# A change to a kernel

A Trainium2 kernel in Tile for eight cores. Each change is traced through the code before it is run; then its result is given, and at the end why.

## The inputs

From the reference program:

~~~python
kernel_name = 'mk_flamingo_gated_d1_seqx_r4_5069a5'
~~~

The reference program's inputs, by name, type and shape, before any split over the cores:

~~~text
x: bfloat16 [8, 512, 256]
ctx_1024: bfloat16 [8, 512, 256]
g_xattn: bfloat16 [1]
g_ffn: bfloat16 [1]
L0_xattn_Wq: bfloat16 [256, 256]
L0_xattn_Wkv: bfloat16 [32, 256]
L0_xattn_Wc: bfloat16 [256, 256]
L0_ffn_gate_w: bfloat16 [256, 8]
L0_ffn_w1: bfloat16 [8, 256, 1024]
L0_ffn_b1: bfloat16 [8, 1024]
L0_ffn_w2: bfloat16 [8, 1024, 256]
L0_ffn_b2: bfloat16 [8, 256]
~~~

## The kernel

This version passes the check below.

~~~python
import concourse.bass as bass
import concourse.tile as tile
from concourse import mybir
F32 = mybir.dt.float32
BF = mybir.dt.bfloat16
U32 = mybir.dt.uint32
AF = mybir.ActivationFunctionType
OP = mybir.AluOpType
AX = mybir.AxisListType
CAP = 112
EPS = 1e-5
BANKS = {"L": 3, "S": 2, "O": 2, "V": 1}
def input_shard_spec():
    b = ("core_a", "core_b", "hbm")
    return {"x": (b, None, None), "ctx_1024": (b, None, None)}
def kernel(tc, ins, outs):
    nc = tc.nc
    out = outs[0]
    V, A, G, T, S = nc.vector, nc.scalar, nc.gpsimd, nc.tensor, nc.sync
    with (
        tc.sbuf_pool(name="cst", bufs=1) as cst,
        tc.sbuf_pool(name="wts", bufs=1) as wts,
        tc.sbuf_pool(name="act", bufs=1) as act,
        tc.sbuf_pool(name="wrk", bufs=3) as wrk,
        tc.psum_pool(name="ps", bufs=1) as ps,
        tc.manual_schedule(),
    ):
        def sb(shape, dt, name, pool=act, **k):
            return pool.tile(shape, dt, name=name, **k)
        def pt(tag, shape, dt=F32, name=None):
            return ps.tile(shape, dt, name=name or ("p" + tag), tag=tag, bufs=BANKS[tag])
        x_sb = sb([128, 4, 256], BF, "x_sb")
        c_sb = sb([128, 4, 256], BF, "c_sb")
        wq = sb([128, 2, 256], BF, "wq")
        wkv = sb([32, 256], BF, "wkv")
        wc = sb([128, 2, 256], BF, "wc")
        gw = sb([128, 2, 8], BF, "gw")
        b1r = sb([64, 128], BF, "b1r")
        b2 = sb([8, 256], BF, "b2")
        gg = sb([128, 2], BF, "gg")
        tg = sb([128, 2], F32, "tg")
        tmp1 = sb([128, 1], F32, "tmp1")
        V.memset(tmp1[:], 0.0)
        cin = ins["ctx_1024"][0].rearrange("(p t) d -> p t d", t=4)
        S.dma_start(out=c_sb[:, 0:2, :], in_=cin[:, 0:2, :])
        A.dma_start(out=c_sb[:, 2:4, :], in_=cin[:, 2:4, :])
        S.dma_start(out=wq[:], in_=ins["L0_xattn_Wq"].rearrange("(k p) d -> p k d", p=128))
        A.dma_start(out=x_sb[:], in_=ins["x"][0].rearrange("(p t) d -> p t d", t=4))
        A.activation(tmp1[:], tmp1[:], AF.Exp)
        S.dma_start(out=wkv[:], in_=ins["L0_xattn_Wkv"][:, :])
        S.dma_start(out=wc[:], in_=ins["L0_xattn_Wc"].rearrange("(k p) d -> p k d", p=128))
        S.dma_start(out=gg[:, 0:1], in_=ins["g_xattn"][None, :].to_broadcast([128, 1]))
        S.dma_start(out=gg[:, 1:2], in_=ins["g_ffn"][None, :].to_broadcast([128, 1]))
        S.dma_start(out=gw[:], in_=ins["L0_ffn_gate_w"].rearrange("(k p) e -> p k e", p=128))
        S.dma_start(out=b1r[:], in_=ins["L0_ffn_b1"].rearrange("e (f p) -> (e f) p", p=128))
        S.dma_start(out=b2[:], in_=ins["L0_ffn_b2"][:, :])
        w1s, w2s = [], []
        for e in range(8):
            w1 = sb([128, 2, 1024], BF, f"w1_{e}", wts)
            w2 = sb([128, 8, 256], BF, f"w2_{e}", wts)
            S.dma_start(out=w1[:], in_=ins["L0_ffn_w1"][e].rearrange("(k p) f -> p k f", p=128))
            S.dma_start(out=w2[:], in_=ins["L0_ffn_w2"][e].rearrange("(f p) d -> p f d", p=128))
            w1s.append(w1)
            w2s.append(w2)
        onesf = sb([128, 128], F32, "onesf", cst)
        ident = sb([128, 128], BF, "ident", cst)
        tri0 = sb([128, 128], BF, "tri0", cst)
        tri = sb([128, 128], BF, "tri", cst)
        onesb = sb([128, 128], BF, "onesb", cst)
        mean = sb([128, 128], BF, "mean", cst)
        V.memset(onesb[:], 1.0)
        V.memset(onesf[:], 1.0)
        V.memset(mean[:], 1.0 / 256)
        G.affine_select(out=ident[:], in_=onesb[:], compare_op=OP.is_equal, fill=0.0, base=0,
                        pattern=[[-1, 128]], channel_multiplier=1)
        G.affine_select(out=tri0[:], in_=onesb[:], compare_op=OP.is_gt, fill=0.0, base=0,
                        pattern=[[1, 128]], channel_multiplier=-1)
        G.affine_select(out=tri[:], in_=tri0[:], compare_op=OP.not_equal, fill=-256.0, base=0,
                        pattern=[[-1, 128]], channel_multiplier=1)
        iota = sb([128, 256], BF, "iota", cst)
        G.iota(iota[:, 0:192], pattern=[[1, 192]], base=-256, channel_multiplier=0,
               allow_small_or_imprecise_dtypes=True)
        G.iota(iota[:, 192:256], pattern=[[1, 64]], base=-128, channel_multiplier=0,
               allow_small_or_imprecise_dtypes=True)
        iota8 = sb([128, 2, 2, 8], F32, "iota8", cst)
        G.iota(iota8[:], pattern=[[0, 4], [1, 8]], base=0, channel_multiplier=0,
               allow_small_or_imprecise_dtypes=True)
        hm = sb([128, 8], F32, "hm", cst)
        hmt = sb([128, 8], F32, "hmt", cst)
        G.affine_select(out=hmt[:], in_=onesf[:, 0:8], compare_op=OP.is_ge, fill=0.0, base=0,
                        pattern=[[-16, 8]], channel_multiplier=1)
        G.affine_select(out=hm[:], in_=hmt[:], compare_op=OP.is_ge, fill=0.0, base=15,
                        pattern=[[16, 8]], channel_multiplier=-1)
        nhalf = sb([128, 4], F32, "nhalf", cst)
        G.memset(nhalf[:], -0.5)
        v1 = sb([128, 34], BF, "v1")
        G.memset(v1[:], 0.0)
        idcs = []
        for hf in range(2):
            idc = sb([128, 272], BF, f"idc{hf}")
            G.tensor_copy(idc[:, 0:128], ident[:])
            G.tensor_copy(idc[:, 144:272], ident[:])
            idcs.append(idc)
        def rstd_of(mv, n, name):
            ve = sb([128, n], F32, name + "ve")
            rs = sb([128, n], F32, name + "rs")
            V.tensor_scalar(ve[:], mv[:, :, 1], EPS, None, op0=OP.add)
            G.tensor_tensor(rs[:], ve[:], nhalf[:, 0:n], op=OP.pow)
            return rs
        cT_ps = pt("S", [128, 2, 512], BF)
        for t in range(4):
            for d in range(2):
                T.transpose(cT_ps[:, d, t * 128:(t + 1) * 128], c_sb[:, t, d * 128:(d + 1) * 128], ident[:])
        cT = sb([128, 2, 512], BF, "cT")
        wqc = sb([128, 2, 256], BF, "wqc")
        mvq = sb([128, 2, 2], F32, "mvq")
        for k in range(2):
            st = sb([128, 6], F32, "stq", wrk)
            V.bn_stats(st[:], wq[:, k, :])
            V.bn_aggr(mvq[:, k, :], st[:])
            V.tensor_scalar(wqc[:, k, :], wq[:, k, :], mvq[:, k, 0:1], None, op0=OP.subtract)
            A.copy(cT[:, k, :], cT_ps[:, k, :])
        xr_ps = pt("S", [128, 2, 512], BF)
        for t in range(4):
            for d in range(2):
                T.transpose(xr_ps[:, d, t * 128:(t + 1) * 128], x_sb[:, t, d * 128:(d + 1) * 128], ident[:])
        xr = sb([128, 2, 512], BF, "xr")
        for d in range(2):
            V.tensor_copy(xr[:, d, :], xr_ps[:, d, :])
        gk = sb([128, 2, 512], BF, "gk")
        g_ps = [pt("O", [128, 512]) for m in range(2)]
        mv1 = sb([128, 4, 2], F32, "mv1")
        def stats1(t):
            st = sb([128, 6], F32, "st1", wrk)
            V.bn_stats(st[:], x_sb[:, t, :])
            V.bn_aggr(mv1[:, t, :], st[:])
        for m in range(2):
            for k in range(2):
                T.matmul(g_ps[m][:], lhsT=wqc[:, k, m * 128:(m + 1) * 128], rhs=cT[:, k, :], start=(k == 0), stop=(k == 1))
        A.copy(gk[:, 0, :], g_ps[0][:])
        stats1(0)
        V.tensor_copy(gk[:, 1, :], g_ps[1][:])
        nmx = sb([128, 4], F32, "nmx")
        ssum = sb([128, 4], F32, "ssum")
        sgn = sb([128, 4, 512], BF, "sgn")
        ties = sb([128, 4], F32, "ties")
        rw = sb([128, 4], BF, "rw")
        scs = [pt("L", [128, 512], name="sc") for t in range(3)] + [pt("V", [128, 512], name="sc")]
        def score(t, k):
            T.matmul(scs[t][:], lhsT=xr[:, k, t * 128:(t + 1) * 128], rhs=gk[:, k, :], start=(k == 0), stop=(k == 1))
        def sign(t):
            V.tensor_reduce(nmx[:, t:t + 1], scs[t][:], axis=AX.X, op=OP.max, negate=True)
            A.activation(sgn[:, t, :], scs[t][:], AF.Sign, bias=nmx[:, t:t + 1], accum_out=ssum[:, t:t + 1])
        def tie(ts):
            V.tensor_scalar(ties[:, ts], ssum[:, ts], 512.0, None, op0=OP.add)
            with nc.allow_low_precision("0/1 row weights"):
                V.reciprocal(rw[:, ts], ties[:, ts])
        score(0, 0)
        score(1, 0)
        stats1(1)
        for t in (0, 1):
            score(t, 1)
            sign(t)
            stats1(2 + t)
        for t in (2, 3):
            for k in range(2):
                score(t, k)
            sign(t)
            if t == 2:
                rs1 = rstd_of(mv1, 4, "a")
        wT_ps = pt("S", [128, 2, 256], BF)
        for k in range(2):
            for d in range(2):
                T.transpose(wT_ps[:, d, k * 128:(k + 1) * 128], wq[:, k, d * 128:(d + 1) * 128], ident[:])
        kvT_ps = pt("S", [128, 2, 32], BF)
        for d in range(2):
            T.transpose(kvT_ps[:, d, :], wkv[:, d * 128:(d + 1) * 128], ident[0:32, 0:32])
        wqT = sb([128, 2, 256], BF, "wqT")
        wkvT = sb([128, 2, 144], BF, "wkvT")
        V.tensor_copy(wkvT[:, :, 0:128].rearrange("p k (r i) -> p k r i", r=8),
                      kvT_ps[:, :, None, 0:16].to_broadcast([128, 2, 8, 16]))
        V.tensor_copy(wkvT[:, :, 128:144], kvT_ps[:, :, 16:32])
        tie(slice(0, 3))
        xh = sb([128, 4, 256], BF, "xh")
        def normx(t):
            V.tensor_scalar(xh[:, t, :], x_sb[:, t, :], mv1[:, t, 0:1], rs1[:, t:t + 1],
                            op0=OP.subtract, op1=OP.mult)
        normx(0)
        tie(slice(3, 4))
        normx(1)
        V.tensor_copy(wqT[:], wT_ps[:])
        kp = sb([128, 4, 128], BF, "kp")
        vp = sb([128, 4, 16], F32, "vp")
        kv_pss = []
        for jj in range(2):
            kv_ps = pt("O", [128, 2, 256])
            for j in range(2):
                jb = jj * 2 + j
                for k in range(2):
                    T.matmul(kv_ps[:, j, 0:144], lhsT=cT[:, k, jb * 128:(jb + 1) * 128], rhs=wkvT[:, k, :],
                             start=(j == 0 and k == 0), stop=(j == 1 and k == 1), skip_group_check=True)
            kv_pss.append(kv_ps)
        cn_ps = pt("L", [128, 4])
        for t in range(4):
            T.matmul(cn_ps[:], lhsT=onesb[:], rhs=rw[:, t:t + 1].to_broadcast([128, 4]), start=(t == 0), stop=False,
                     skip_group_check=True)
            for j in range(4):
                T.matmul(cn_ps[:, j:j + 1], lhsT=sgn[:, t, j * 128:(j + 1) * 128], rhs=rw[:, t:t + 1],
                         start=False, stop=(j == 3 and t == 3), skip_group_check=True)
        cnt = sb([128, 4], F32, "cnt")
        mskb = sb([128, 4], BF, "mskb")
        V.tensor_scalar(mskb[:], cn_ps[:], 1e-3, None, op0=OP.is_gt)
        V.tensor_copy(cnt[:], cn_ps[:])
        xT = sb([128, 2, 512], BF, "xT")
        qT = sb([128, 2, 512], BF, "qT")
        xT_ps = pt("S", [128, 2, 512], BF)
        def xtrans(hf):
            for t in (2 * hf, 2 * hf + 1):
                for d in range(2):
                    T.transpose(xT_ps[:, d, t * 128:(t + 1) * 128], xh[:, t, d * 128:(d + 1) * 128], ident[:])
            c = slice(hf * 256, hf * 256 + 256)
            A.copy(xT[:, :, c], xT_ps[:, :, c])
        def qproj(hf):
            c = slice(hf * 256, hf * 256 + 256)
            q_ps = pt("S", [128, 2, 256])
            for m in range(2):
                for k in range(2):
                    T.matmul(q_ps[:, m, :], lhsT=wqT[:, k, m * 128:(m + 1) * 128], rhs=xT[:, k, c],
                             start=(m == 0 and k == 0), stop=(m == 1 and k == 1), skip_group_check=True)
            A.copy(qT[:, :, c], q_ps[:])
        for jj in range(2):
            A.copy(kp[:, jj * 2:jj * 2 + 2, :], kv_pss[jj][:, :, 0:128])
        xtrans(0)
        for jj in range(2):
            A.copy(vp[:, jj * 2:jj * 2 + 2, :], kv_pss[jj][:, :, 128:144])
        rk_ps = pt("L", [128, 4])
        T.matmul(rk_ps[:], lhsT=tri[:], rhs=mskb[:], start=True, stop=False, skip_group_check=True)
        for j in range(1, 4):
            T.matmul(rk_ps[:, j:4], lhsT=onesb[:], rhs=mskb[:, 0:4 - j], start=False, stop=(j == 3), skip_group_check=True)
        rk = sb([128, 4], F32, "rk")
        V.tensor_copy(rk[:], rk_ps[:])
        qproj(0)
        P = sb([128, 4, 256], BF, "P")
        for j in range(4):
            V.tensor_scalar(P[:, j, :], iota[:], rk[:, j:j + 1], None, op0=OP.is_equal)
        kT_ps = pt("L", [128, 192])
        for j in range(4):
            T.matmul(kT_ps[:], lhsT=kp[:, j, :], rhs=P[:, j, 0:192], start=(j == 0), stop=(j == 3))
        kTb = sb([128, 320], BF, "kTb")
        V.tensor_copy(kTb[:, 0:192], kT_ps[:])
        A.copy(kTb[:, 192:320], kT_ps[:, 0:128])
        kst = sb([128, 4, 384], BF, "kst")
        def kmask(r):
            a, b = 2 * r, 2 * r + 1
            V.tensor_scalar(kst[:, r, 0:192], kTb[:, 0:192], hm[:, a:a + 1], None, op0=OP.mult)
            V.tensor_scalar(kst[:, r, 192:384], kTb[:, 128:320], hm[:, b:b + 1], None, op0=OP.mult)
        kmask(0)
        kmask(1)
        vx = sb([128, 4, 17], BF, "vx")
        V.tensor_tensor(vx[:, :, 0:16], vp[:], cnt[:, :, None].to_broadcast([128, 4, 16]), op=OP.mult)
        V.tensor_copy(vx[:, :, 16], cnt[:])
        v0 = sb([128, 17], BF, "v0")
        def values():
            v_ps = pt("S", [128, 2, 17])
            for s in range(2):
                for j in range(4):
                    T.matmul(v_ps[:, s, :], lhsT=P[:, j, s * 128:(s + 1) * 128], rhs=vx[:, j, :],
                             start=(s == 0 and j == 0), stop=(s == 1 and j == 3), skip_group_check=True)
            V.tensor_copy(v0[:], v_ps[:, 0, :])
            V.tensor_copy(v1[0:64, 0:17], v_ps[0:64, 1, :])
            V.tensor_copy(v1[64:128, 17:34], v_ps[64:128, 1, :])
        wcT = sb([128, 2, 256], BF, "wcT")
        b1T = sb([128, 64], F32, "b1T")
        gwc = sb([128, 2, 8], BF, "gwc")
        htg = sb([128, 2], F32, "htg")
        def side():
            A.activation(tg[:], gg[:], AF.Tanh)
            wcT_ps = pt("S", [128, 2, 256], BF)
            for k in range(2):
                for d in range(2):
                    T.transpose(wcT_ps[:, d, k * 128:(k + 1) * 128], wc[:, k, d * 128:(d + 1) * 128], ident[:])
            V.tensor_scalar(wcT[:], wcT_ps[:], tg[:, 0:1], None, op0=OP.mult)
            b1_ps = pt("S", [128, 64], BF)
            T.transpose(b1_ps[:], b1r[:], ident[0:64, 0:64])
            V.tensor_copy(b1T[:], b1_ps[:])
            gm_ps = pt("S", [128, 8])
            for k in range(2):
                T.matmul(gm_ps[:], lhsT=mean[:], rhs=gw[:, k, :], start=(k == 0), stop=(k == 1))
            V.tensor_tensor(gwc[:], gw[:], gm_ps[:, None, :].to_broadcast([128, 2, 8]), op=OP.subtract)
            V.tensor_scalar(htg[:, 0:1], tg[:, 1:2], 0.5, None, op0=OP.mult)
            V.tensor_scalar(htg[:, 1:2], tg[:, 1:2], -0.5, None, op0=OP.mult)
        o_bfs = [sb([128, 2, 256], BF, f"o_bf{hf}") for hf in range(2)]
        oTs = [sb([128, 2, 2, 128], BF, f"oT{hf}") for hf in range(2)]
        opvs = {}
        def qk(hf, m, g):
            q = qT[:, m, hf * 256:(hf + 1) * 256]
            ex = sb([128, 6, 256], BF, "ex", wrk)
            for i in range(2):
                r = 2 * g + i
                lg = pt("L", [128, 2, 256])
                T.matmul(lg[:, 0, :], lhsT=kst[:, r, 128:256], rhs=q, start=True, stop=False, skip_group_check=True)
                T.matmul(lg[:, 1, :], lhsT=kst[:, r, 0:128], rhs=q, start=False, stop=True, skip_group_check=True)
                A.activation(ex[:, 2 * i:2 * i + 2, :], lg[:], AF.Exp, scale=0.25)
            lg = pt("L", [128, 2, 256])
            for i in range(2):
                T.matmul(lg[:, i, :], lhsT=kst[:, 2 * g + i, 256:384], rhs=q, start=(i == 0), stop=(i == 1),
                         skip_group_check=True)
            A.activation(ex[:, 4:6, :], lg[:], AF.Exp, scale=0.25)
            return ex
        def pv(hf, m, g, ex):
            if g == 0:
                opvs[hf, m] = pt("V", [128, 2, 8, 17])
            opv = opvs[hf, m]
            for i in range(2):
                r = 2 * g + i
                for t in range(2):
                    tt = slice(t * 128, (t + 1) * 128)
                    dst = opv[:, t, 2 * r:2 * r + 2, :]
                    T.matmul(dst, lhsT=ex[:, 2 * i, tt], rhs=v1[:], start=(r == 0 and t == 0), stop=False,
                             skip_group_check=True)
                    T.matmul(dst[:, 0, :], lhsT=ex[:, 2 * i + 1, tt], rhs=v0[:], start=False, stop=False,
                             skip_group_check=True)
                    T.matmul(dst[:, 1, :], lhsT=ex[:, 4 + i, tt], rhs=v0[:], start=False, stop=(r == 3 and t == 1),
                             skip_group_check=True)
            if g == 1:
                rec = sb([128, 2, 8], F32, "rec", wrk)
                V.reciprocal(rec[:], opv[:, :, :, 16])
                for t in range(2):
                    V.tensor_tensor(o_bfs[hf][:, t, m * 128:(m + 1) * 128].rearrange("p (h i) -> p h i", h=8),
                                    opv[:, t, :, 0:16], rec[:, t, :, None].to_broadcast([128, 8, 16]), op=OP.mult)
        def otrans(hf, m):
            oT_ps = pt("S", [128, 2, 128], BF)
            for t in range(2):
                T.transpose(oT_ps[:, t, :], o_bfs[hf][:, t, m * 128:(m + 1) * 128], ident[:])
            V.tensor_copy(oTs[hf][:, m], oT_ps[:])
        res = {}
        accs = {}
        def outproj(hf, d):
            if d == 0:
                accs[hf] = pt("O", [128, 2, 256], name=f"acc{hf}")
                for t in range(2):
                    T.matmul(accs[hf][:, t, :], lhsT=ident[:], rhs=x_sb[:, hf * 2 + t, :], start=(t == 0), stop=False,
                             skip_group_check=True)
            for t in range(2):
                T.matmul(accs[hf][:, t, :], lhsT=oTs[hf][:, d, t, :], rhs=wcT[:, d, :], start=False, stop=False,
                         skip_group_check=True)
        def route(hf):
            acc, oT = accs[hf], oTs[hf]
            xw = sb([128, 2, 256], BF, f"xw{hf}")
            V.tensor_copy(xw[:], acc[:])
            yield
            x2T_ps = pt("S", [128, 2, 2, 128], BF)
            for t in range(2):
                for d in range(2):
                    T.transpose(x2T_ps[:, d, t, :], xw[:, t, d * 128:(d + 1) * 128], ident[:])
            mv = sb([128, 2, 2], F32, f"mv{hf}")
            x2T = sb([128, 2, 2, 128], BF, f"x2T{hf}")
            def stats(t):
                st = sb([128, 6], F32, "st2", wrk)
                V.bn_stats(st[:], acc[:, t, :])
                V.bn_aggr(mv[:, t, :], st[:])
            stats(0)
            V.tensor_copy(x2T[:], x2T_ps[:])
            yield
            gl_ps = pt("S", [128, 2, 8])
            for t in range(2):
                for d in range(2):
                    T.matmul(gl_ps[:, t, :], lhsT=x2T[:, d, t, :], rhs=gwc[:, d, :], start=(t == 0 and d == 0),
                             stop=(t == 1 and d == 1), skip_group_check=True)
            stats(1)
            rs = rstd_of(mv, 2, f"b{hf}")
            gl = sb([128, 2, 8], F32, f"gl{hf}")
            V.tensor_copy(gl[:], gl_ps[:])
            mx = sb([128, 2, 8], F32, f"mx{hf}")
            ix = sb([128, 2, 8], U32, f"ix{hf}")
            for t in range(2):
                V.max(mx[:, t, :], gl[:, t, :])
            for t in range(2):
                V.max_index(ix[:, t, :], mx[:, t, :], gl[:, t, :])
            eq = sb([128, 2, 2, 8], BF, f"eq{hf}")
            V.tensor_tensor(eq[:], iota8[:], ix[:, :, 0:2, None].to_broadcast([128, 2, 2, 8]), op=OP.is_equal)
            Mb = sb([128, 2, 8], BF, f"Mb{hf}")
            V.tensor_tensor(Mb[:], eq[:, :, 0], eq[:, :, 1], op=OP.add)
            yield
            pos_ps = pt("S", [128, 2, 8])
            T.matmul(pos_ps[:], lhsT=tri[:], rhs=Mb[:], start=True, stop=False, skip_group_check=True)
            T.matmul(pos_ps[:, 1, :], lhsT=onesb[:], rhs=Mb[:, 0, :], start=False, stop=True, skip_group_check=True)
            x2 = sb([128, 2, 256], BF, f"x2{hf}")
            for t in range(2):
                V.tensor_scalar(x2[:, t, :], xw[:, t, :], mv[:, t, 0:1], rs[:, t:t + 1], op0=OP.subtract, op1=OP.mult)
            pos = sb([128, 2, 8], F32, f"pos{hf}")
            V.tensor_copy(pos[:], pos_ps[:])
            Pall = sb([128, 2, 8, CAP], BF, f"Pall{hf}")
            res[hf] = (acc, x2, Pall, pos)
            onehot(hf * 8)
            yield
            df = sb([128, 2], F32, f"df{hf}")
            V.tensor_tensor(df[:], mx[:, :, 0], mx[:, :, 1], op=OP.subtract)
            V.tensor_tensor(df[:], df[:], rs[:], op=OP.mult)
            th = sb([128, 2], F32, f"th{hf}")
            A.activation(th[:], df[:], AF.Tanh, scale=0.5)
            onehot(hf * 8 + 1)
            yield
            wt = sb([128, 2, 2], F32, f"wt{hf}")
            V.tensor_scalar(wt[:, :, 0], th[:], htg[:, 0:1], htg[:, 0:1], op0=OP.mult, op1=OP.add)
            V.tensor_scalar(wt[:, :, 1], th[:], htg[:, 1:2], htg[:, 0:1], op0=OP.mult, op1=OP.add)
            cw = sb([128, 2, 2, 8], F32, f"cw{hf}")
            V.tensor_tensor(cw[:], eq[:], wt[:, :, :, None].to_broadcast([128, 2, 2, 8]), op=OP.mult)
            cb = idcs[hf][:, 128:144].rearrange("p (t e) -> p t e", t=2)
            V.tensor_tensor(cb, cw[:, :, 0], cw[:, :, 1], op=OP.add)
            yield
            cT2_ps = pt("S", [8, 2, 128], BF)
            for t in range(2):
                T.transpose(cT2_ps[:, t, :], cb[:, t, :], ident[:])
            cT2 = sb([8, 2, 128], BF, f"cT2{hf}")
            V.tensor_copy(cT2[:], cT2_ps[:])
            yield
            for t in range(2):
                T.matmul(acc[:, t, :], lhsT=cT2[:, t, :], rhs=b2[:], start=False, stop=False, skip_group_check=True)
            yield
        xes, hs, pws, ys, wss = {}, {}, {}, {}, {}
        def onehot(i):
            hf, e = divmod(i, 8)
            acc, x2, Pall, pos = res[hf]
            for t in range(2):
                V.tensor_scalar(Pall[:, t, e, :], iota[:, 0:CAP], pos[:, t, e:e + 1], None, op0=OP.is_equal)
        def dispatch(i):
            hf, e = divmod(i, 8)
            acc, x2, Pall, pos = res[hf]
            xe_ps = pt("S", [128, 2, CAP])
            for d in range(2):
                for t in range(2):
                    T.matmul(xe_ps[:, d, :], lhsT=x2[:, t, d * 128:(d + 1) * 128], rhs=Pall[:, t, e, :],
                             start=(d == 0 and t == 0), stop=(d == 1 and t == 1), skip_group_check=True)
            xe = sb([128, 2, CAP], BF, "xe", wrk)
            V.tensor_copy(xe[:], xe_ps[:])
            xes[i] = xe
        def up(i, g):
            e = i % 8
            if g == 0:
                hs[i] = sb([128, 8, CAP], BF, "h", wrk)
            h = hs[i]
            h_ps = pt("L", [128, 4, CAP])
            for f4 in range(4):
                f = g * 4 + f4
                for k in range(2):
                    T.matmul(h_ps[:, f4, :], lhsT=w1s[e][:, k, f * 128:(f + 1) * 128], rhs=xes[i][:, k, :],
                             start=(f4 == 0 and k == 0), stop=(f4 == 3 and k == 1), skip_group_check=True)
            for f4 in range(4):
                f = g * 4 + f4
                A.activation(h[:, f, :], h_ps[:, f4, :], AF.Gelu, bias=b1T[:, e * 8 + f:e * 8 + f + 1])
        def slots(i):
            hf, e = divmod(i, 8)
            Pall, idc = res[hf][2], idcs[hf]
            pT_ps = pt("S", [CAP, 264])
            T.matmul(pT_ps[:, 0:136], lhsT=Pall[:, 0, e, :], rhs=idc[:, 0:136], start=True, stop=False, skip_group_check=True)
            T.matmul(pT_ps[:, 128:264], lhsT=Pall[:, 1, e, :], rhs=idc[:, 136:272], start=False, stop=True, skip_group_check=True)
            pw = sb([CAP, 264], BF, "pw", wrk)
            ws = sb([CAP, 1], F32, "ws", wrk)
            V.tensor_copy(pw[:], pT_ps[:])
            V.tensor_copy(ws[:], pT_ps[:, 128 + e:129 + e])
            pws[i], wss[i] = pw, ws
        def down(i):
            e = i % 8
            y_ps = pt("V", [CAP, 256])
            for f in range(8):
                T.matmul(y_ps[:], lhsT=hs[i][:, f, :], rhs=w2s[e][:, f, :], start=(f == 0), stop=(f == 7))
            y = sb([CAP, 256], BF, "y", wrk)
            V.tensor_scalar(y[:], y_ps[:], wss[i][:, 0:1], None, op0=OP.mult)
            ys[i] = y
        def combine(i):
            hf, e = divmod(i, 8)
            acc = res[hf][0]
            for t in range(2):
                T.matmul(acc[:, t, :], lhsT=pws[i][:, t * 136:t * 136 + 128], rhs=ys[i][:], start=False,
                         stop=(e == 7 and t == 1), skip_group_check=True)
        def finish_half(hf):
            acc = res[hf][0]
            mine = sb([128, 2, 256], BF, f"mine{hf}")
            every = sb([128, 8, 2, 256], BF, f"every{hf}")
            if hf == 0:
                V.tensor_copy(mine[:], acc[:])
            else:
                V.tensor_copy(mine[:, 0, :], acc[:, 0, :])
                A.copy(mine[:, 1, :], acc[:, 1, :])
            with tc.collective(replica_groups=[list(range(8))], shared_outs=[every[:]], sems=1) as cc:
                (recv,) = cc.sems
                inc = cc.remote_dma_broadcast_einops(every[:], mine[:], remote_sem=recv, repeat="R p t d -> S p R t d")
                cc.wait_inc(recv, inc, acquire=[every[:]])
            S.dma_start(out=out.rearrange("b (p t) d -> p b t d", t=4)[:, :, hf * 2:hf * 2 + 2, :], in_=every[:])
        def step(gen, n=1):
            for _ in range(n):
                next(gen, None)
        groups = [(m, g) for m in range(2) for g in range(2)]
        e00 = qk(0, 0, 0)
        values()
        kmask(2)
        kmask(3)
        e01 = qk(0, 0, 1)
        normx(2)
        normx(3)
        pv(0, 0, 0, e00)
        xtrans(1)
        e10 = qk(0, 1, 0)
        pv(0, 0, 1, e01)
        qproj(1)
        side()
        e11 = qk(0, 1, 1)
        pv(0, 1, 0, e10)
        otrans(0, 0)
        outproj(0, 0)
        e00 = qk(1, 0, 0)
        pv(0, 1, 1, e11)
        otrans(0, 1)
        r0, r1 = route(0), route(1)
        e01 = qk(1, 0, 1)
        outproj(0, 1)
        step(r0)
        pv(1, 0, 0, e00)
        step(r0)
        e10 = qk(1, 1, 0)
        step(r0)
        pv(1, 0, 1, e01)
        step(r0)
        e11 = qk(1, 1, 1)
        A.activation(tmp1[:], tmp1[:], AF.Gelu)
        dispatch(0)
        step(r0)
        up(0, 0)
        up(0, 1)
        pv(1, 1, 0, e10)
        otrans(1, 0)
        step(r0)
        dispatch(1)
        step(r0)
        outproj(1, 0)
        slots(0)
        pv(1, 1, 1, e11)
        step(r0)
        for i in range(1, 18):
            if i < 16:
                up(i, 0)
            if i == 1:
                otrans(1, 1)
            if 2 <= i:
                combine(i - 2)
                if i - 2 == 7:
                    finish_half(0)
            if i < 16:
                up(i, 1)
            if i == 1:
                outproj(1, 1)
            step(r1)
            if 2 <= i < 8 or 9 <= i < 16:
                if i + 1 < 16 and i != 7:
                    pass
            if i < 15 and (i + 1) % 8 not in (0, 1):
                onehot(i + 1)
            if i < 15:
                dispatch(i + 1)
            if i < 16:
                slots(i)
            if i <= 16:
                down(i - 1)
            step(r1)
        finish_half(1)
~~~

## The check

Each version is built for the chip and then run in the instruction-level simulator with its race detector on. The run must end, and the outputs must be finite and agree with the reference within bounds. A version can fail by a data race, a semaphore race, a deadlock, NaN or inf, wrong values, a read of memory that it has not written, or a refusal by the build. The simulator fills memory that was never written with NaN and refuses most reads of bytes that still belong to an earlier tile. Tile gives a tile its slot at its first write; tiles of one tag take their slots in the order in which the code first writes them, while other ready work may be reordered; a deadlock over slots is found when the kernel is built.

## Change 1, to the kernel above

~~~diff
--- before.py
+++ after.py
@@ -42,9 +42,9 @@
         tmp1 = sb([128, 1], F32, "tmp1")
         V.memset(tmp1[:], 0.0)
         cin = ins["ctx_1024"][0].rearrange("(p t) d -> p t d", t=4)
-        S.dma_start(out=c_sb[:, 0:2, :], in_=cin[:, 0:2, :])
-        A.dma_start(out=c_sb[:, 2:4, :], in_=cin[:, 2:4, :])
         S.dma_start(out=wq[:], in_=ins["L0_xattn_Wq"].rearrange("(k p) d -> p k d", p=128))
+        A.dma_start(out=c_sb[:, 0:2, :], in_=cin[:, 0:2, :])
+        S.dma_start(out=c_sb[:, 2:4, :], in_=cin[:, 2:4, :])
         A.dma_start(out=x_sb[:], in_=ins["x"][0].rearrange("(p t) d -> p t d", t=4))
         A.activation(tmp1[:], tmp1[:], AF.Exp)
         S.dma_start(out=wkv[:], in_=ins["L0_xattn_Wkv"][:, :])
@@ -102,32 +102,31 @@
             G.tensor_copy(idc[:, 144:272], ident[:])
             idcs.append(idc)
         def rstd_of(mv, n, name):
-            ve = sb([128, n], F32, name + "ve")
             rs = sb([128, n], F32, name + "rs")
-            V.tensor_scalar(ve[:], mv[:, :, 1], EPS, None, op0=OP.add)
-            G.tensor_tensor(rs[:], ve[:], nhalf[:, 0:n], op=OP.pow)
+            G.tensor_scalar(rs[:], mv[:, :, 1], EPS, -0.5, op0=OP.add, op1=OP.pow)
             return rs
-        cT_ps = pt("S", [128, 2, 512], BF)
-        for t in range(4):
-            for d in range(2):
-                T.transpose(cT_ps[:, d, t * 128:(t + 1) * 128], c_sb[:, t, d * 128:(d + 1) * 128], ident[:])
-        cT = sb([128, 2, 512], BF, "cT")
+        warm_ps = pt("V", [128, 512], name="warm")
+        for i in range(6):
+            T.matmul(warm_ps[:, 0:128], lhsT=onesb[:], rhs=onesb[:], start=True, stop=True)
         wqc = sb([128, 2, 256], BF, "wqc")
         mvq = sb([128, 2, 2], F32, "mvq")
+        sts = [sb([128, 6], F32, "stq", wrk) for k in range(2)]
         for k in range(2):
-            st = sb([128, 6], F32, "stq", wrk)
-            V.bn_stats(st[:], wq[:, k, :])
-            V.bn_aggr(mvq[:, k, :], st[:])
+            V.bn_stats(sts[k][:], wq[:, k, :])
+        for k in range(2):
+            V.bn_aggr(mvq[:, k, :], sts[k][:])
+        for k in range(2):
             V.tensor_scalar(wqc[:, k, :], wq[:, k, :], mvq[:, k, 0:1], None, op0=OP.subtract)
-            A.copy(cT[:, k, :], cT_ps[:, k, :])
-        xr_ps = pt("S", [128, 2, 512], BF)
-        for t in range(4):
+        cT_ps = pt("S", [128, 2, 512], BF)
+        for tt in ((0, 1), (2, 3)):
             for d in range(2):
-                T.transpose(xr_ps[:, d, t * 128:(t + 1) * 128], x_sb[:, t, d * 128:(d + 1) * 128], ident[:])
-        xr = sb([128, 2, 512], BF, "xr")
+                for t in tt:
+                    T.transpose(cT_ps[:, d, t * 128:(t + 1) * 128], c_sb[:, t, d * 128:(d + 1) * 128], ident[:])
+        cTs = [sb([128, 512], BF, f"cT{d}") for d in range(2)]
         for d in range(2):
-            V.tensor_copy(xr[:, d, :], xr_ps[:, d, :])
-        gk = sb([128, 2, 512], BF, "gk")
+            A.copy(cTs[d][:], cT_ps[:, d, :])
+        gks = [sb([128, 512], BF, f"gk{m}") for m in range(2)]
+        xrs = [sb([128, 512], BF, f"xr{m}") for m in range(2)]
         g_ps = [pt("O", [128, 512]) for m in range(2)]
         mv1 = sb([128, 4, 2], F32, "mv1")
         def stats1(t):
@@ -136,103 +135,108 @@
             V.bn_aggr(mv1[:, t, :], st[:])
         for m in range(2):
             for k in range(2):
-                T.matmul(g_ps[m][:], lhsT=wqc[:, k, m * 128:(m + 1) * 128], rhs=cT[:, k, :], start=(k == 0), stop=(k == 1))
-        A.copy(gk[:, 0, :], g_ps[0][:])
+                T.matmul(g_ps[m][:], lhsT=wqc[:, k, m * 128:(m + 1) * 128], rhs=cTs[k][:], start=(k == 0), stop=(k == 1))
+        xr_ps = pt("S", [128, 2, 512], BF)
+        for d in range(2):
+            for t in range(4):
+                T.transpose(xr_ps[:, d, t * 128:(t + 1) * 128], x_sb[:, t, d * 128:(d + 1) * 128], ident[:])
+        kvT_ps = pt("L", [128, 2, 32], BF, name="kvT")
+        for d in range(2):
+            T.transpose(kvT_ps[:, d, :], wkv[:, d * 128:(d + 1) * 128], ident[0:32, 0:32])
+        wkvT = sb([128, 2, 144], BF, "wkvT")
+        V.tensor_copy(wkvT[:, :, 0:128].rearrange("p k (r i) -> p k r i", r=8),
+                      kvT_ps[:, :, None, 0:16].to_broadcast([128, 2, 8, 16]))
+        V.tensor_copy(wkvT[:, :, 128:144], kvT_ps[:, :, 16:32])
+        A.copy(gks[0][:], g_ps[0][:])
+        V.tensor_copy(xrs[0][:], xr_ps[:, 0, :])
+        A.copy(gks[1][:], g_ps[1][:])
+        V.tensor_copy(xrs[1][:], xr_ps[:, 1, :])
         stats1(0)
-        V.tensor_copy(gk[:, 1, :], g_ps[1][:])
+        stats1(1)
+        rs1 = sb([128, 4], F32, "rs1")
+        def rstd1(hf):
+            G.tensor_scalar(rs1[:, 2 * hf:2 * hf + 2], mv1[:, 2 * hf:2 * hf + 2, 1], EPS, -0.5, op0=OP.add, op1=OP.pow)
         nmx = sb([128, 4], F32, "nmx")
         ssum = sb([128, 4], F32, "ssum")
-        sgn = sb([128, 4, 512], BF, "sgn")
+        sgns = [sb([128, 512], BF, f"sgn{t}") for t in range(4)]
         ties = sb([128, 4], F32, "ties")
         rw = sb([128, 4], BF, "rw")
         scs = [pt("L", [128, 512], name="sc") for t in range(3)] + [pt("V", [128, 512], name="sc")]
         def score(t, k):
-            T.matmul(scs[t][:], lhsT=xr[:, k, t * 128:(t + 1) * 128], rhs=gk[:, k, :], start=(k == 0), stop=(k == 1))
+            T.matmul(scs[t][:], lhsT=xrs[k][:, t * 128:(t + 1) * 128], rhs=gks[k][:], start=(k == 0), stop=(k == 1))
         def sign(t):
             V.tensor_reduce(nmx[:, t:t + 1], scs[t][:], axis=AX.X, op=OP.max, negate=True)
-            A.activation(sgn[:, t, :], scs[t][:], AF.Sign, bias=nmx[:, t:t + 1], accum_out=ssum[:, t:t + 1])
+            A.activation(sgns[t][:], scs[t][:], AF.Sign, bias=nmx[:, t:t + 1], accum_out=ssum[:, t:t + 1])
         def tie(ts):
             V.tensor_scalar(ties[:, ts], ssum[:, ts], 512.0, None, op0=OP.add)
             with nc.allow_low_precision("0/1 row weights"):
                 V.reciprocal(rw[:, ts], ties[:, ts])
+        kp = sb([128, 4, 128], BF, "kp")
+        vp = sb([128, 4, 16], F32, "vp")
+        kv_pss = []
+        def kvproj(jj):
+            kv_ps = pt("O", [128, 2, 256])
+            for j in range(2):
+                jb = jj * 2 + j
+                for k in range(2):
+                    T.matmul(kv_ps[:, j, 0:144], lhsT=cTs[k][:, jb * 128:(jb + 1) * 128], rhs=wkvT[:, k, :],
+                             start=(j == 0 and k == 0), stop=(j == 1 and k == 1), skip_group_check=True)
+            kv_pss.append(kv_ps)
         score(0, 0)
         score(1, 0)
-        stats1(1)
-        for t in (0, 1):
-            score(t, 1)
+        score(0, 1)
+        score(1, 1)
+        for k in range(2):
+            score(2, k)
+        for k in range(2):
+            score(3, k)
+        for t in range(4):
             sign(t)
-            stats1(2 + t)
-        for t in (2, 3):
-            for k in range(2):
-                score(t, k)
-            sign(t)
-            if t == 2:
-                rs1 = rstd_of(mv1, 4, "a")
         wT_ps = pt("S", [128, 2, 256], BF)
         for k in range(2):
             for d in range(2):
                 T.transpose(wT_ps[:, d, k * 128:(k + 1) * 128], wq[:, k, d * 128:(d + 1) * 128], ident[:])
-        kvT_ps = pt("S", [128, 2, 32], BF)
-        for d in range(2):
-            T.transpose(kvT_ps[:, d, :], wkv[:, d * 128:(d + 1) * 128], ident[0:32, 0:32])
+        kvproj(0)
+        kvproj(1)
         wqT = sb([128, 2, 256], BF, "wqT")
-        wkvT = sb([128, 2, 144], BF, "wkvT")
-        V.tensor_copy(wkvT[:, :, 0:128].rearrange("p k (r i) -> p k r i", r=8),
-                      kvT_ps[:, :, None, 0:16].to_broadcast([128, 2, 8, 16]))
-        V.tensor_copy(wkvT[:, :, 128:144], kvT_ps[:, :, 16:32])
-        tie(slice(0, 3))
         xh = sb([128, 4, 256], BF, "xh")
         def normx(t):
             V.tensor_scalar(xh[:, t, :], x_sb[:, t, :], mv1[:, t, 0:1], rs1[:, t:t + 1],
                             op0=OP.subtract, op1=OP.mult)
+        rstd1(0)
         normx(0)
-        tie(slice(3, 4))
         normx(1)
+        tie(slice(0, 4))
+        cn_ps = pt("L", [128, 4])
+        xT = sb([128, 2, 2, 256], BF, "xT")
+        qTs = [sb([128, 2, 256], BF, f"qT{hf}") for hf in range(2)]
+        xTp = {}
+        def xtrans(hf):
+            xTp[hf] = pt("S", [128, 2, 2, 128], BF)
+            for t in range(2):
+                for d in range(2):
+                    T.transpose(xTp[hf][:, d, t, :], xh[:, 2 * hf + t, d * 128:(d + 1) * 128], ident[:])
+        def qproj(hf):
+            q_ps = pt("S", [128, 2, 256])
+            for m in range(2):
+                for k in range(2):
+                    T.matmul(q_ps[:, m, :], lhsT=wqT[:, k, m * 128:(m + 1) * 128], rhs=xT[:, hf, k, :],
+                             start=(m == 0 and k == 0), stop=(m == 1 and k == 1), skip_group_check=True)
+            A.copy(qTs[hf][:], q_ps[:])
+        xtrans(0)
+        for jj in range(2):
+            A.copy(kp[:, jj * 2:jj * 2 + 2, :], kv_pss[jj][:, :, 0:128])
         V.tensor_copy(wqT[:], wT_ps[:])
-        kp = sb([128, 4, 128], BF, "kp")
-        vp = sb([128, 4, 16], F32, "vp")
-        kv_pss = []
-        for jj in range(2):
-            kv_ps = pt("O", [128, 2, 256])
-            for j in range(2):
-                jb = jj * 2 + j
-                for k in range(2):
-                    T.matmul(kv_ps[:, j, 0:144], lhsT=cT[:, k, jb * 128:(jb + 1) * 128], rhs=wkvT[:, k, :],
-                             start=(j == 0 and k == 0), stop=(j == 1 and k == 1), skip_group_check=True)
-            kv_pss.append(kv_ps)
-        cn_ps = pt("L", [128, 4])
         for t in range(4):
             T.matmul(cn_ps[:], lhsT=onesb[:], rhs=rw[:, t:t + 1].to_broadcast([128, 4]), start=(t == 0), stop=False,
                      skip_group_check=True)
             for j in range(4):
-                T.matmul(cn_ps[:, j:j + 1], lhsT=sgn[:, t, j * 128:(j + 1) * 128], rhs=rw[:, t:t + 1],
+                T.matmul(cn_ps[:, j:j + 1], lhsT=sgns[t][:, j * 128:(j + 1) * 128], rhs=rw[:, t:t + 1],
                          start=False, stop=(j == 3 and t == 3), skip_group_check=True)
         cnt = sb([128, 4], F32, "cnt")
         mskb = sb([128, 4], BF, "mskb")
         V.tensor_scalar(mskb[:], cn_ps[:], 1e-3, None, op0=OP.is_gt)
-        V.tensor_copy(cnt[:], cn_ps[:])
-        xT = sb([128, 2, 512], BF, "xT")
-        qT = sb([128, 2, 512], BF, "qT")
-        xT_ps = pt("S", [128, 2, 512], BF)
-        def xtrans(hf):
-            for t in (2 * hf, 2 * hf + 1):
-                for d in range(2):
-                    T.transpose(xT_ps[:, d, t * 128:(t + 1) * 128], xh[:, t, d * 128:(d + 1) * 128], ident[:])
-            c = slice(hf * 256, hf * 256 + 256)
-            A.copy(xT[:, :, c], xT_ps[:, :, c])
-        def qproj(hf):
-            c = slice(hf * 256, hf * 256 + 256)
-            q_ps = pt("S", [128, 2, 256])
-            for m in range(2):
-                for k in range(2):
-                    T.matmul(q_ps[:, m, :], lhsT=wqT[:, k, m * 128:(m + 1) * 128], rhs=xT[:, k, c],
-                             start=(m == 0 and k == 0), stop=(m == 1 and k == 1), skip_group_check=True)
-            A.copy(qT[:, :, c], q_ps[:])
-        for jj in range(2):
-            A.copy(kp[:, jj * 2:jj * 2 + 2, :], kv_pss[jj][:, :, 0:128])
-        xtrans(0)
-        for jj in range(2):
-            A.copy(vp[:, jj * 2:jj * 2 + 2, :], kv_pss[jj][:, :, 128:144])
+        V.tensor_copy(xT[:, 0], xTp[0][:])
         rk_ps = pt("L", [128, 4])
         T.matmul(rk_ps[:], lhsT=tri[:], rhs=mskb[:], start=True, stop=False, skip_group_check=True)
         for j in range(1, 4):
@@ -240,22 +244,27 @@
         rk = sb([128, 4], F32, "rk")
         V.tensor_copy(rk[:], rk_ps[:])
         qproj(0)
-        P = sb([128, 4, 256], BF, "P")
+        A.copy(cnt[:], cn_ps[:])
+        for jj in range(2):
+            A.copy(vp[:, jj * 2:jj * 2 + 2, :], kv_pss[jj][:, :, 128:144])
+        Ps = [sb([128, 256], BF, f"P{j}") for j in range(4)]
         for j in range(4):
-            V.tensor_scalar(P[:, j, :], iota[:], rk[:, j:j + 1], None, op0=OP.is_equal)
+            V.tensor_scalar(Ps[j][:], iota[:], rk[:, j:j + 1], None, op0=OP.is_equal)
         kT_ps = pt("L", [128, 192])
         for j in range(4):
-            T.matmul(kT_ps[:], lhsT=kp[:, j, :], rhs=P[:, j, 0:192], start=(j == 0), stop=(j == 3))
-        kTb = sb([128, 320], BF, "kTb")
-        V.tensor_copy(kTb[:, 0:192], kT_ps[:])
-        A.copy(kTb[:, 192:320], kT_ps[:, 0:128])
-        kst = sb([128, 4, 384], BF, "kst")
+            T.matmul(kT_ps[:], lhsT=kp[:, j, :], rhs=Ps[j][:, 0:192], start=(j == 0), stop=(j == 3))
+        kTa = sb([128, 192], BF, "kTa")
+        kTc = sb([128, 192], BF, "kTc")
+        V.tensor_copy(kTa[:], kT_ps[:])
+        A.copy(kTc[:, 64:192], kT_ps[:, 0:128])
+        A.copy(kTc[:, 0:64], kT_ps[:, 128:192])
+        ksts = [sb([128, 384], BF, f"kst{r}") for r in range(4)]
         def kmask(r):
             a, b = 2 * r, 2 * r + 1
-            V.tensor_scalar(kst[:, r, 0:192], kTb[:, 0:192], hm[:, a:a + 1], None, op0=OP.mult)
-            V.tensor_scalar(kst[:, r, 192:384], kTb[:, 128:320], hm[:, b:b + 1], None, op0=OP.mult)
-        kmask(0)
-        kmask(1)
+            V.tensor_scalar(ksts[r][:, 0:192], kTa[:], hm[:, a:a + 1], None, op0=OP.mult)
+            V.tensor_scalar(ksts[r][:, 192:384], kTc[:], hm[:, b:b + 1], None, op0=OP.mult)
+        for r in range(4):
+            kmask(r)
         vx = sb([128, 4, 17], BF, "vx")
         V.tensor_tensor(vx[:, :, 0:16], vp[:], cnt[:, :, None].to_broadcast([128, 4, 16]), op=OP.mult)
         V.tensor_copy(vx[:, :, 16], cnt[:])
@@ -264,7 +273,7 @@
             v_ps = pt("S", [128, 2, 17])
             for s in range(2):
                 for j in range(4):
-                    T.matmul(v_ps[:, s, :], lhsT=P[:, j, s * 128:(s + 1) * 128], rhs=vx[:, j, :],
+                    T.matmul(v_ps[:, s, :], lhsT=Ps[j][:, s * 128:(s + 1) * 128], rhs=vx[:, j, :],
                              start=(s == 0 and j == 0), stop=(s == 1 and j == 3), skip_group_check=True)
             V.tensor_copy(v0[:], v_ps[:, 0, :])
             V.tensor_copy(v1[0:64, 0:17], v_ps[0:64, 1, :])
@@ -273,13 +282,14 @@
         b1T = sb([128, 64], F32, "b1T")
         gwc = sb([128, 2, 8], BF, "gwc")
         htg = sb([128, 2], F32, "htg")
-        def side():
+        def side0():
             A.activation(tg[:], gg[:], AF.Tanh)
             wcT_ps = pt("S", [128, 2, 256], BF)
             for k in range(2):
                 for d in range(2):
                     T.transpose(wcT_ps[:, d, k * 128:(k + 1) * 128], wc[:, k, d * 128:(d + 1) * 128], ident[:])
             V.tensor_scalar(wcT[:], wcT_ps[:], tg[:, 0:1], None, op0=OP.mult)
+        def side1():
             b1_ps = pt("S", [128, 64], BF)
             T.transpose(b1_ps[:], b1r[:], ident[0:64, 0:64])
             V.tensor_copy(b1T[:], b1_ps[:])
@@ -292,22 +302,24 @@
         o_bfs = [sb([128, 2, 256], BF, f"o_bf{hf}") for hf in range(2)]
         oTs = [sb([128, 2, 2, 128], BF, f"oT{hf}") for hf in range(2)]
         opvs = {}
-        def qk(hf, m, g):
-            q = qT[:, m, hf * 256:(hf + 1) * 256]
-            ex = sb([128, 6, 256], BF, "ex", wrk)
-            for i in range(2):
+        exs = {}
+        def qk(hf, m, g, i):
+            q = qTs[hf][:, m, :]
+            if i == 0:
+                exs[hf, m, g] = sb([128, 6, 256], BF, "ex", wrk)
+            ex = exs[hf, m, g]
+            lg = pt("L", [128, 2, 256])
+            if i < 2:
                 r = 2 * g + i
-                lg = pt("L", [128, 2, 256])
-                T.matmul(lg[:, 0, :], lhsT=kst[:, r, 128:256], rhs=q, start=True, stop=False, skip_group_check=True)
-                T.matmul(lg[:, 1, :], lhsT=kst[:, r, 0:128], rhs=q, start=False, stop=True, skip_group_check=True)
-                A.activation(ex[:, 2 * i:2 * i + 2, :], lg[:], AF.Exp, scale=0.25)
-            lg = pt("L", [128, 2, 256])
-            for i in range(2):
-                T.matmul(lg[:, i, :], lhsT=kst[:, 2 * g + i, 256:384], rhs=q, start=(i == 0), stop=(i == 1),
-                         skip_group_check=True)
-            A.activation(ex[:, 4:6, :], lg[:], AF.Exp, scale=0.25)
-            return ex
-        def pv(hf, m, g, ex):
+                T.matmul(lg[:, 0, :], lhsT=ksts[r][:, 128:256], rhs=q, start=True, stop=False, skip_group_check=True)
+                T.matmul(lg[:, 1, :], lhsT=ksts[r][:, 0:128], rhs=q, start=False, stop=True, skip_group_check=True)
+            else:
+                for c in range(2):
+                    T.matmul(lg[:, c, :], lhsT=ksts[2 * g + c][:, 256:384], rhs=q, start=(c == 0), stop=(c == 1),
+                             skip_group_check=True)
+            A.activation(ex[:, 2 * i:2 * i + 2, :], lg[:], AF.Exp, scale=0.25)
+        def pv(hf, m, g):
+            ex = exs[hf, m, g]
             if g == 0:
                 opvs[hf, m] = pt("V", [128, 2, 8, 17])
             opv = opvs[hf, m]
@@ -491,76 +503,94 @@
         def step(gen, n=1):
             for _ in range(n):
                 next(gen, None)
-        groups = [(m, g) for m in range(2) for g in range(2)]
-        e00 = qk(0, 0, 0)
+        lgs = iter([(hf, m, g, i) for hf in range(2) for m in range(2) for g in range(2) for i in range(3)])
+        def nx(n=1):
+            for _ in range(n):
+                qk(*next(lgs))
+        nx(3)
         values()
-        kmask(2)
-        kmask(3)
-        e01 = qk(0, 0, 1)
+        nx(2)
+        stats1(2)
+        stats1(3)
+        rstd1(1)
         normx(2)
         normx(3)
-        pv(0, 0, 0, e00)
+        pv(0, 0, 0)
+        nx(1)
         xtrans(1)
-        e10 = qk(0, 1, 0)
-        pv(0, 0, 1, e01)
+        V.tensor_copy(xT[:, 1], xTp[1][:])
+        nx(1)
+        pv(0, 0, 1)
+        side0()
+        nx(1)
         qproj(1)
-        side()
-        e11 = qk(0, 1, 1)
-        pv(0, 1, 0, e10)
+        nx(1)
+        side1()
+        nx(1)
+        pv(0, 1, 0)
         otrans(0, 0)
+        nx(1)
         outproj(0, 0)
-        e00 = qk(1, 0, 0)
-        pv(0, 1, 1, e11)
+        nx(1)
+        r0, r1 = route(0), route(1)
+        nx(1)
+        pv(0, 1, 1)
+        nx(2)
         otrans(0, 1)
-        r0, r1 = route(0), route(1)
-        e01 = qk(1, 0, 1)
+        nx(1)
+        pv(1, 0, 0)
         outproj(0, 1)
         step(r0)
-        pv(1, 0, 0, e00)
-        step(r0)
-        e10 = qk(1, 1, 0)
-        step(r0)
-        pv(1, 0, 1, e01)
-        step(r0)
-        e11 = qk(1, 1, 1)
+        nx(2)
+        step(r0)
+        nx(1)
+        pv(1, 0, 1)
+        step(r0)
+        nx(2)
+        otrans(1, 0)
+        step(r0)
+        nx(1)
+        pv(1, 1, 0)
+        outproj(1, 0)
+        nx(2)
         A.activation(tmp1[:], tmp1[:], AF.Gelu)
         dispatch(0)
         step(r0)
         up(0, 0)
+        step(r0)
+        dispatch(1)
         up(0, 1)
-        pv(1, 1, 0, e10)
-        otrans(1, 0)
-        step(r0)
-        dispatch(1)
-        step(r0)
-        outproj(1, 0)
+        pv(1, 1, 1)
+        step(r0)
         slots(0)
-        pv(1, 1, 1, e11)
-        step(r0)
-        for i in range(1, 18):
+        otrans(1, 1)
+        up(1, 0)
+        outproj(1, 1)
+        step(r0)
+        step(r1)
+        up(1, 1)
+        onehot(2)
+        step(r1)
+        dispatch(2)
+        slots(1)
+        down(0)
+        step(r1)
+        onehot(3)
+        for i in range(2, 18):
             if i < 16:
                 up(i, 0)
-            if i == 1:
-                otrans(1, 1)
-            if 2 <= i:
-                combine(i - 2)
-                if i - 2 == 7:
-                    finish_half(0)
+            combine(i - 2)
+            if i - 2 == 7:
+                finish_half(0)
             if i < 16:
                 up(i, 1)
-            if i == 1:
-                outproj(1, 1)
             step(r1)
-            if 2 <= i < 8 or 9 <= i < 16:
-                if i + 1 < 16 and i != 7:
-                    pass
-            if i < 15 and (i + 1) % 8 not in (0, 1):
-                onehot(i + 1)
             if i < 15:
                 dispatch(i + 1)
             if i < 16:
                 slots(i)
             if i <= 16:
                 down(i - 1)
-            step(r1)
+            if i < 14 and (i + 2) % 8 not in (0, 1):
+                onehot(i + 2)
         finish_half(1)
~~~

### Trace

1. Hunks in diff order.
 - DMA heads: `wq` goes first on S; the `c_sb` halves swap between A and S.
 - `rstd_of`: one G `tensor_scalar` with add then pow; `ve` is gone.
 - Six `warm_ps` matmuls in tag V; `cT`, `gk`, `xr`, `sgn` become lists; `stq` tiles split; `kvT_ps` moves to tag L.
 - `stats1`/`rstd1` per half; `score` and `sign` reordered; `kvproj` function; one `tie(slice(0, 4))`.
 - `xT` becomes [128,2,2,256]; `xTp[hf]` is a tile per half in tag S; `qTs`; the `xT` copy moves from A to V; `cnt` is copied by A.
 - `Ps`, `kTa`/`kTc` and `ksts` replace single tiles.
 - `side` is split; `qk` runs one third per call, through `nx`.
 - The tail is rescheduled; loop from 2; `onehot(i + 2)`.

2. Loads. `c_sb[:, 0:2, :]` by A and `c_sb[:, 2:4, :]` by S still cover all four t. `wq` is loaded once and `x_sb` stays. All bytes have a writer before the transposes.

3. `G.tensor_scalar(rs[:], mv[:, :, 1], EPS, -0.5, ...)`: `mv` and `rs` are SBUF F32 tiles, so GpSimd touches no PSUM. Arithmetic is (var+EPS)^-0.5, as before. The passing code already ran pow on G with `nhalf`. `rs1` columns 0:2 come from `rstd1(0)` after `stats1(0)` and `stats1(1)`; `normx(0)`, `normx(1)` follow. Columns 2:4 come from `rstd1(1)` after `stats1(2)`, `stats1(3)`, before `normx(2)`, `normx(3)`. Closed.

4. Warm tile: does an unread V tile block `scs[3]`? V has one slot. Its six accesses are earlier PE matmuls with `onesb` (V memset), so it is released after them, and `score(3, 0)` takes the slot. No read of unwritten bytes occurs.

5. Tag L, three slots. `kvT` takes 0, `scs[0]` 1, `scs[1]` 2, `scs[2]` slot 0 after the two `wkvT` copies, which are issued earlier. `cn_ps` is first written after all signs; `rk_ps` and `kT_ps` take the next two. The first `lg` needs one of these three slots released: the readers of `cn_ps` are the V `mskb` op and `A.copy(cnt[:], cn_ps[:])`, both issued before `nx(3)`. Each later `lg` is read by its own Exp immediately. No cycle.

6. Tag S, two slots. `cT_ps`, `xr_ps`, `wT_ps` (after the `cTs` copies), `xTp[0]` (after the `xrs` copies), `q_ps` (after `V.tensor_copy(wqT...)`), `v_ps` (after the `xT[:, 0]` copy), `xTp[1]` (after the `qTs[0]` copy), `wcT_ps` (after the three `v` copies), `q_ps` for half 1 (after the `xT[:, 1]` copy). Every needed reader is issued before the next writer. The route and slot tiles are read in the same stage that writes them.

7. Tag O: two `g_ps`, two `kv_ps`, `acc0`, `acc1`. The `kp` and `vp` copies precede `outproj(0, 0)`. `acc1` takes the other slot at `outproj(1, 0)`. Tag V: `opv` for (0,0) is read in `pv(0, 0, 1)` before `pv(0, 1, 0)`; likewise through (1,1), read in `pv(1, 1, 1)`, which stands before `down(0)`.

8. `ex` tiles: eight tiles, three slots, tile n starting at index 3n. By hand: `nx(3)` gives 0-2, `nx(2)` 3-4, `pv(0, 0, 0)` reads tile 0, then 5, 6, `pv(0, 0, 1)` reads 3-5. Then 7, 8, 9: index 9 opens tile 3 in tile 0's slot, already consumed. `pv(0, 1, 0)` reads 6-8. Then 10, 11, 12 (tile 4 over tile 1, consumed), `pv(0, 1, 1)` reads 9-11. Then 13-15, `pv(1, 0, 0)` reads 12-14; 16-18, `pv(1, 0, 1)` reads 15-17; 19-21, `pv(1, 1, 0)` reads 18-20; 22-23, then `pv(1, 1, 1)` reads 21-23. Total is 24, the iterator's length. Index 12 is the first use of `qTs[1]`, after `qproj(1)`. Closed.

9. `kTc`: formerly `kTb[:, 128:320]` was kT[128:192] followed by kT[0:128]. Now `kTc[:, 0:64]` takes kT[128:192] and `kTc[:, 64:192]` takes kT[0:128]. Same values. V and A both read the `kT_ps` bank; the Trainium skill says read-against-read on one bank collides, but Tile orders accesses of two engines to one bank within a tensor.

10. The route generator: stage 1 `xw`, 2 `x2T`, 3 `Mb`, 4 `res`/`onehot(0)`, 5 `onehot(1)`, 6 `cb`, 7 `cT2`, 8 the `b2` matmul. Four steps of `r0` precede `dispatch(0)`; the fifth precedes `dispatch(1)`; the sixth precedes `slots(0)`. Stage 1 needs `outproj(0, 1)`, issued just before. `r1` starts after `outproj(1, 1)`.

11. The expert loop. The prologue gives `onehot(2)`, `dispatch(2)`, `slots(0)`, `slots(1)`, `down(0)`, `onehot(3)`. Trip i=2: `up(2, 0)`, `combine(0)`, `r1` stage 4 (`onehot(8)`), `dispatch(3)`, `slots(2)`, `down(1)`, `onehot(4)`. Trip i=3 does `onehot(9)`, i=4 writes `cb` for half 1, i=6 adds `b2`. Trip i=7: `dispatch(8)` has its one-hot. Trip i=9: `combine(7)` and then `finish_half(0)`. The last `onehot` is 15 at i=13, before `dispatch(15)` at i=14. At i=17 only `combine(15)` remains, with `ys[15]` from i=16. Slots of three: `h` 3 needs `down(0)`, `pw` 3 needs `combine(0)`, both earlier.

12. Shapes: `V.tensor_copy(xT[:, 0], xTp[0][:])` writes [128,2,256] from [128,2,2,128]. Does the builder refuse unequal ranks? Both hold 512 elements per partition in the order d, t, column, so values land right: `xT[:, hf, k, :]` is chunk k, 256 tokens. Elsewhere the elementwise code rearranges to equal shapes; a matmul does pass with `dst` [128,2,17] against `v1[:]` [128,34]. The Trainium skill does not say that a copy needs equal ranks. It stays a residual build risk.

13. Weighing: no race, slot cycle or unwritten read was found, and values match the older arithmetic. The riskiest new access is the unequal-rank copy of `xTp`, whose element order and count match; next is the `ex` slot reuse at index 9, closed by `pv(0, 0, 0)` being issued earlier. The forecast is a pass, with a build refusal over that copy as the main alternative.

Verdict before the run: it passes the check (chance of passing: 77 in 100).

### Result

The version was refused by the build.

~~~text
AssertionError: tensor_scalar on nc.gpsimd: op0=add and op1=pow must each be one of bypass, add, subtract, mult, max, min, is_equal, is_gt, is_ge, is_le, is_lt, the Pool engine's TENSOR_SCALAR op set (neuron-cc: NCC_IXCG966 "Instruction engine check failed (Pool)"; a bit-vector op pair is a Vector-engine-only form there, NCC_IBIR766). not_equal and the bit-vector ops run on nc.vector.tensor_scalar; divide, pow, mod and abs_max on neither engine's tensor_scalar
~~~

## Trying a fix

The message says that `nc.gpsimd`'s `tensor_scalar` got `op0=add` and `op1=pow`, and that `pow` is in neither engine's `tensor_scalar` op set. The change set this off with two lines: `G.tensor_scalar(rs[:], mv[:, :, 1], EPS, -0.5, op0=OP.add, op1=OP.pow)` in `rstd_of`, and its twin over `rs1` and `mv1` in `rstd1`. `rstd1(0)` is called first, so its line meets the builder first. The earlier kernel added EPS on V and ran `pow` as `G.tensor_tensor` with `nhalf`, a form that passed. A repair must supply (var+EPS)^-0.5 without `pow` in a `tensor_scalar`. Moving the line to V is no cure, since the message excludes it there. Both places take the older pair, with `rstd1` still working per half.

~~~diff
--- before.py
+++ after.py
@@ -104,5 +104,7 @@
         def rstd_of(mv, n, name):
             rs = sb([128, n], F32, name + "rs")
-            G.tensor_scalar(rs[:], mv[:, :, 1], EPS, -0.5, op0=OP.add, op1=OP.pow)
+            ve = sb([128, n], F32, name + "ve")
+            V.tensor_scalar(ve[:], mv[:, :, 1], EPS, None, op0=OP.add)
+            G.tensor_tensor(rs[:], ve[:], nhalf[:, 0:n], op=OP.pow)
             return rs
         warm_ps = pt("V", [128, 512], name="warm")
@@ -155,6 +157,9 @@
         stats1(1)
         rs1 = sb([128, 4], F32, "rs1")
+        ve1 = sb([128, 4], F32, "ve1")
         def rstd1(hf):
-            G.tensor_scalar(rs1[:, 2 * hf:2 * hf + 2], mv1[:, 2 * hf:2 * hf + 2, 1], EPS, -0.5, op0=OP.add, op1=OP.pow)
+            c = slice(2 * hf, 2 * hf + 2)
+            V.tensor_scalar(ve1[:, c], mv1[:, c, 1], EPS, None, op0=OP.add)
+            G.tensor_tensor(rs1[:, c], ve1[:, c], nhalf[:, c], op=OP.pow)
         nmx = sb([128, 4], F32, "nmx")
         ssum = sb([128, 4], F32, "ssum")
~~~

No `tensor_scalar` carries `pow` any more, and both instructions of the pair stood in the passing kernel. `nhalf` has four columns, so both halves fit; the new tiles take 4 bytes per column and are written before they are read. The V add follows its statistics in code order, so no cycle arises. The main remaining risk is a fault that the refusal hid, above all the copy from `xTp` with unequal ranks. A pass is somewhat more likely than not. Chance of passing: 69 in 100.

The patched version passed the check.

The run confirms that the build accepts the add on V with the `pow` in `G.tensor_tensor`, and that no hidden fault stopped the version, the unequal-rank copy from `xTp` included; it was not run on a chip. The patch cures the fault for the check. It gives up the fused call and brings `ve` back, while the per-half split stays. Both places were mended in one run, so neither was tested alone.

## Why change 1 failed

The deciding rule comes from the message: each op of a `tensor_scalar` has to be in the op set of that instruction on its engine, and the set belongs to the instruction form, not to the engine as a whole. What protected these lines before the change was the form: V did only the add, and G raised `ve` to `nhalf` in a `tensor_tensor`, which the build accepts.

On a chip. The build refuses this version, so no program exists and nothing reaches a chip.

The trace in hindsight. Step 3 went wrong. It checked memory, arithmetic and order, and for the op itself relied on "The passing code already ran pow on G with `nhalf`". That was `tensor_tensor`; the new line is `tensor_scalar`, and it was assumed without a check that an op legal in one is legal in the other. The diff itself showed the change of form: it deletes `ve` and puts one fused call in place of two instructions. The exact op set is printed only in the message, so before the run knowledge of the builder's rule was needed to be certain.

Step 12 spent the doubt on `V.tensor_copy(xT[:, 0], xTp[0][:])`; the patched version keeps that copy and passes, so the build accepts these unequal ranks.

Step 2 checked that the reordered loads still write every byte that the transposes read, which was sound.

To carry over. When a change moves an op into another instruction form, as in fusing two instructions into a `tensor_scalar`, check each op against that form's op set on its engine; `pow` accepted in a `tensor_tensor` on GpSimd does not show that `tensor_scalar` takes it on either engine.
